# A change to a kernel

A Trainium2 kernel in raw Bass. Each change is traced through the code before it is run; then its result is given, and at the end why.

## The inputs

From the reference program:

~~~python
kernel_name = 'mk_adaln_d1_jaxref_r8_f4a0f6'
~~~

The reference program's inputs, by name, type and shape:

~~~text
L0_attn_x: float32 [2, 1024, 256]
L0_attn_Wq: float32 [256, 2048]
L0_attn_bq: float32 [2048]
L0_attn_Wk: float32 [256, 2048]
L0_attn_bk: float32 [2048]
L0_attn_Wv: float32 [256, 2048]
L0_attn_bv: float32 [2048]
L0_attn_Wo: float32 [2048, 256]
L0_attn_bo: float32 [256]
L0_ffn_wq_gate: int32 [704, 256]
L0_ffn_s_gate: float32 [704]
L0_ffn_wq_up: int32 [704, 256]
L0_ffn_s_up: float32 [704]
L0_ffn_wq_down: int32 [256, 704]
L0_ffn_s_down: float32 [256]
L0_c: float32 [2, 256]
L0_wmod: float32 [256, 1536]
~~~

## The kernel

This version passes the check below. Parts that the changes do not touch are left out, as marked.

~~~python
from contextlib import ExitStack
import numpy as np
import concourse.bass as bass
from concourse import mybir
F32 = mybir.dt.float32
F32R = mybir.dt.float32r
BF16 = mybir.dt.bfloat16
I32 = mybir.dt.int32
ALU = mybir.AluOpType
ACT = mybir.ActivationFunctionType
AX = mybir.AxisListType.X
P = 128
BATCH, SEQ, DIM = 2, 1024, 256
HEADS, DH = 16, 128
INNER = HEADS * DH
HID = 704
TOK = BATCH * SEQ
KT = DIM // P
NQ = SEQ // P
NTT = TOK // P
CH = 512
NCH = TOK // CH
HM = (HID + P - 1) // P
HLAST = HID - (HM - 1) * P
PAIRS = HEADS // 2
UNITS = 2 * BATCH
TILES = UNITS * NQ
EPS = 1e-5
SCALE = DH ** -0.5
# ... lines 30 to 32 left out
COL_BQ, COL_BK, COL_BV = 0, HEADS, 2 * HEADS
COL_C = 3 * HEADS
COL_SG = COL_C + BATCH * KT
COL_SU = COL_SG + HM
COL_SD = COL_SU + HM
NCOLS = COL_SD + KT
SROWS = NCOLS - COL_SG
MOD_SA, MOD_CA, MOD_SB, MOD_CB, MOD_GA, MOD_GB = (KT * j for j in range(6))
# ... lines 41 to 47 left out
LATE_TURNS = [("w", n) for n in range(W_EARLY)] + [("h", n) for n in range(4)] \
# ... lines 49 to 51 left out
P_BLOCKS = 18
T_GROUPS = [(t + 4) // 4 for t in ORDER]
T_FIRST = [sum(T_GROUPS[:s]) for s in range(NQ)]
T_UNIT = sum(T_GROUPS)
ALL_UNITS = PAIRS * UNITS
WQ, WK, WV, WO = range(4)
TENSOR_PLAN = """make:K0+ make:Q0+ scores:0 turn:6.0- turn:7.0- scores:1 scores:2 turn:7.1- make:P0- turn:0.0
# ... lines 59 to 61 left out
SCALAR_PLAN = """out:K0+ exp:7- turn:6.0- exp:0 split:V out:Q0+ turn:7.0- turn:7.1- high:P0- turn:0.0 exp:1 exp:2
        high:P1- high:K0+ high:Q0+ turn:1.0 out:K1+ turn:1.1 split:K exp:3 turn:2.0 exp:4 out:Q1+ turn:3.0
        split:Q exp:5 turn:3.1 turn:4.0 high:V0 high:K1+ high:V1 turn:5.0 exp:6 split:O turn:5.1 high:Q1+"""
VECTOR_PLAN = """max:0 turn:6.0- turn:7.0- turn:7.1- max:1 low:P0- add:K0+ max:2 turn:0.0 add:Q0+ low:P1- max:3
        sum:W00- turn:1.0 max:4 sum:W01- turn:1.1 turn:2.0 sum:W10- max:5 turn:3.0 sum:W11- add:K1+ turn:3.1
# ... lines 67 to 72 stand in the diff
        what, name = token.rstrip("+-").split(":")
        v = u + {"+": 1, "-": -1}.get(token[-1], 0)
        if what == "split":
            which = "QKVO".index(name)
# ... lines 77 to 82 stand in the diff
            elif v == ALL_UNITS and what in ("make", "out") and name[1] == "0":
                out.append((what, v, ("gate", "KQ".index(name[0]))))
        elif name[0] == "V":
            piece = ("v", 2 * (v // UNITS) + 1 + v % UNITS // 2, v % 2 * 2 + int(name[1]))
            if v >= 0 and piece[1] < 2 * PAIRS:
                out.append((what, v, piece))
        elif v == -1 and name[0] == "P":
            out.append((what, v, ("v", 0, 2 + int(name[1]))))
        elif 0 <= v < ALL_UNITS:
            if name[0] == "P":
                out.append((what, v, ("pv", v, int(name[1]))))
            elif name[0] == "W":
                out.append((what, v, ("wo", v, int(name[1]), int(name[2]))))
            else:
                out.append((what, v, tuple(int(x) for x in name.split("."))))
# ... lines 98 to 116 stand in the diff
        return self.count(PIECE_AT[piece] + 1, PIECES_PER_PASS)
    def rank(self, piece, more=0):
        return self.count(RANK[piece] + more, PER_PASS[piece[0]])
    def bank(self, piece):
        return PIECE_AT[piece] % 2
# ... lines 122 to 124 left out
    def tiles(self, u, step):
# ... lines 126 to 132 left out
def build(nc, x, wq, bq, wk, bk, wv, bv, wo, bo, wq_gate, s_gate, wq_up, s_up, wq_down, s_down, c, wmod,
          cos, sin, out):
    with ExitStack() as ctx:
        def sem(name):
            return ctx.enter_context(nc.semaphore(name))
        base = (nc.sbuf_base + 31) // 32 * 32
        KB = 1024
        A_HTH, A_HTL, A_Y = 0, 16 * KB, 32 * KB
        A_QK, A_V, A_PT = 48 * KB, 80 * KB, 112 * KB
        A_W, A_ROPE, A_RAW, A_P, A_SMALL = 148 * KB, 172 * KB, 188 * KB, 194 * KB, 194 * KB + 512 * P_BLOCKS
        A_WO, A_O = A_W + 12 * KB, A_W + 16 * KB
        small_at = [A_SMALL]
        def at(name, offset, shape, dt):
            return nc.alloc_sbuf_tensor_at(name, shape, dt, offset=base + offset)
        def small(name, shape, dt):
            size = int(np.prod(shape[1:])) * (2 if dt == BF16 else 4)
            t = at(name, small_at[0], shape, dt)
            small_at[0] += (size + 31) // 32 * 32
            return t
        hT_hi = at("hT_hi", A_HTH, [P, KT, TOK], F32R)
        hT_lo = at("hT_lo", A_HTL, [P, KT, TOK], F32R)
# ... lines 154 to 173 left out
        ident = small("ident", [P, P], F32)
        ident_b = small("ident_b", [P, P], BF16)
        mask_b = small("mask_b", [P, P], BF16)
        attn_bias = small("attn_bias", [P, DIM], F32)
        cols = small("cols", [P, NCOLS], F32)
# ... lines 179 to 181 left out
        mod = small("mod", [P, 6 * KT, BATCH], F32)
        sign = small("sign", [P, 2 * KT, BATCH], F32)
        magnitude = small("magnitude", [P, 2 * KT, BATCH], F32)
        bn = small("bn", [P, NTT, 6], F32)
        mv = small("mv", [P, NTT, 2], F32)
        var = small("var", [P, NTT], F32)
# ... lines 188 to 201 stand in the diff
        swapped_b = at("swapped_b", A_V + 28 * KB, [P, 2, CH], F32)
# ... lines 203 to 209 stand in the diff
        int_down = at("int_down", A_RAW, [P, KT, HID], I32)
        f_gate = at("f_gate", A_W, [P, HM, DIM], F32)
# ... lines 212 to 226 left out
        half_sgu = small("half_sgu", [P, HM], F32)
        half_sg = small("half_sg", [P, HM], F32)
# ... lines 229 to 233 left out
        ps_s = ctx.enter_context(nc.psum_tensor("ps_s", [P, 2, SEQ], F32))
        ps_t = ctx.enter_context(nc.psum_tensor("ps_t", [P, 2, CH], F32))
        ps_r = ctx.enter_context(nc.psum_tensor("ps_r", [P, 2, CH], F32))
        zeroed = sem("zeroed")
# ... lines 238 to 241 left out
        s_rows_ready = sem("s_rows_ready")
        x_ready = [sem(f"x_ready{n}") for n in range(NCH)]
        wmod_a_ready = sem("wmod_a_ready")
        wmod_b_ready = sem("wmod_b_ready")
        tables_ready = sem("tables_ready")
        raw_ready = [sem(f"raw_{x}_ready") for x in ("wq", "wk", "wv", "wo")]
        wo_all_ready = sem("wo_all_ready")
        cols_turned = sem("cols_turned")
        cols_ready = sem("cols_ready")
        tanh_ready = sem("tanh_ready")
        silu_ready = sem("silu_ready")
        mod_made = sem("mod_made")
        mod_ready = sem("mod_ready")
        var_ready = sem("var_ready")
        root_ready = sem("root_ready")
        xn_ready = sem("xn_ready")
# ... lines 258 to 265 stand in the diff
        w_hi_ready = [sem(f"{x}_hi_ready") for x in ("wq", "wk", "wv", "wo")]
        w_ready = [sem(f"{x}_ready") for x in ("wq", "wk", "wv", "wo")]
# ... lines 268 to 273 left out
        piece_made = sem("piece_made")
        y_added = sem("y_added")
# ... lines 276 to 279 left out
        qk_sum = sem("qk_sum")
# ... lines 281 to 287 left out
        gates_ready = sem("gates_ready")
        g_ready = sem("g_ready")
        ints_ready = [sem(f"int_{x}_ready") for x in ("gate", "up", "down")]
# ... lines 291 to 296 left out
        wf_ready = [sem(f"f_{x}_ready") for x in ("gate", "up", "down")]
# ... lines 298 to 316 left out
        wmod_t = wmod.rearrange("(k p) (j d) -> p k j d", p=P, d=DIM)
        w_t = [w.rearrange("(k p) n -> p k n", p=P) for w in (wq, wk, wv)]
        wo_t = wo.rearrange("(h p) n -> p h n", p=P)
        LAST = PAIRS - 1
        COLS_BANK = (0, CH, 2 * BATCH * KT)
        GROUPS4 = TOK // CH * KT
# ... lines 323 to 342 left out
        def _(sp):
            def load_w(j, n):
# ... lines 345 to 348 left out
                sp.dma_start(w_buffers[j][0], src).then_inc(raw_ready[j], 16)
            def load_x(n):
                sp.dma_start(x_in[:, 4 * n:4 * n + 4, :], x_t[:, 4 * n:4 * n + 4, :]).then_inc(x_ready[n], 16)
            def load_mod(j, part, done):
# ... lines 353 to 366 stand in the diff
            sp.dma_start(sin_sb[:, :], sin).then_inc(tables_ready, 16)
            load_w(WV, 0)
            def swap_halves(ps, piece):
                q = RANK[piece] % 2
                src, dst = rope_buffers(piece)
                sp.wait_ge(straight_ready, ps.rank(piece, 1))
                half = DH // 2
                for a, b in ((0, half), (half, 0)):
                    sp.dma_start(dst[a:a + half, q, :], src[b:b + half, q, :])\
                        .then_inc(first_swapped[RANK[piece]] if piece in FIRST_QK else swapped_ready[q], 16)
# ... lines 377 to 383 stand in the diff
                        for j, shared in ((WK, WK), (WQ, WQ), (WV, WO)):
                            sp.wait_ge(w_ready[shared], ps.passes(n))
                            load_w(j, ps.passes(n))
# ... lines 387 to 408 stand in the diff
            with sp.Fori(0, LAST) as i:
                run(Span(1, 1 + UNITS, i))
            run(Span(1 + LAST * UNITS, ALL_UNITS - 1))
            def load_x2(n):
                sp.dma_start(x2[:, 4 * n:4 * n + 4, :], x_t[:, 4 * n:4 * n + 4, :]).then_inc(x2_in_ready[n], 16)
# ... lines 414 to 427 left out
            for first, size in OUT_TILES:
                sp.wait_ge(out_ready, first + size)
                sp.dma_start(out_t[:, first:first + size, :], y[:, first:first + size, :]).then_inc(stored, 16)
            sp.wait_ge(stored, 16 * len(OUT_TILES))
# ... lines 432 to 437 stand in the diff
            pool.affine_select(out=ident[:, :], in_=ident[:, :], compare_op=ALU.not_equal, fill=1.0, base=0,
                               pattern=[[-1, P]], channel_multiplier=1).then_inc(pool_chain, 1)
# ... lines 440 to 442 left out
            pool.tensor_copy(ident_b[:, :], ident[:, :]).then_inc(consts_ready, 1)
# ... lines 444 to 462 left out
            pool.wait_ge(tables_ready, 32)
            for n, piece in enumerate(FIRST_QK):
# ... lines 465 to 474 stand in the diff
                        w_low(x, ps.passes(piece))
            run(Span(0, 1))
# ... lines 477 to 479 left out
            def residual(n):
                part = (slice(None), slice(4 * n, 4 * n + 4), slice(None))
# ... lines 482 to 528 left out
        def _(act):
# ... lines 530 to 562 left out
            def col_out(first, size, n):
                act.wait_ge(cols_turned, n)
                nc.scalar.activation(cols[:, first:first + size], ps_s[:, 0, COLS_BANK[n - 1]:COLS_BANK[n - 1] + size],
                                     ACT.Copy).then_inc(cols_ready, 1)
            def mod_out(n):
                act.wait_ge(mod_made, n + 1)
                first, last = ((MOD_SA, MOD_SB), (MOD_SB, MOD_GB + KT))[n]
                nc.scalar.activation(mod[:, first:last, :],
                                     ps_s[:, 1, CH * n:CH * n + (last - first) * BATCH].rearrange("p (j b) -> p j b", b=BATCH),
                                     ACT.Copy).then_inc(mod_ready, 1)
            def roots(n, tiles):
                act.wait_ge(var_ready, n)
                nc.scalar.activation(root[:, tiles], var[:, tiles], ACT.Sqrt).then_inc(root_ready, 1)
# ... lines 576 to 591 stand in the diff
                act.wait_ge(raw_ready[j], 16)
                w_high(j)
# ... lines 594 to 616 stand in the diff
                nc.scalar.activation(
                    turned_at(ORDER[step], k0, k1)(pT_hi),
# ... lines 619 to 635 left out
            def do(ps, what, x, piece):
                if what == "exp":
                    exponentials(ps, x, *piece)
                elif what == "turn":
                    turn_out(ps, x, *piece)
# ... lines 641 to 647 stand in the diff
                for work in ps.work(SCALAR_PLAN):
                    do(ps, *work)
# ... lines 650 to 668 left out
            def h2_out(n):
# ... lines 670 to 674 left out
                shift, gain = mod[:, MOD_SB + k, b:b + 1], mod[:, MOD_CB + k, b:b + 1]
                nc.scalar.activation(h2_32[:, n % 4, :], src, ACT.Identity, bias=shift, scale=gain)
                nc.scalar.activation(hT_hi[:, k, n // KT * CH:n // KT * CH + CH], src, ACT.Identity, bias=shift,
                                     scale=gain).then_inc(h2_hi_ready, 1)
            ending = Span(ALL_UNITS, ALL_UNITS + 1)
            work = ending.work(SCALAR_PLAN)
            for x in work:
                if x[0] != "high":
# ... lines 683 to 689 stand in the diff
            for n in range(GROUPS4 // 2):
                h2_out(n)
# ... lines 692 to 698 left out
            for n in range(NCH * HM):
# ... lines 700 to 704 left out
                nc.scalar.activation(tanh_g[0:size, n % 2, :], ps_s[0:size, n % 2, 0:CH], ACT.Tanh,
                                     scale=half_sg[0:size, m:m + 1])\
                    .then_inc(tanh_g_ready, 1)
                if n >= 1:
                    gu_high(n - 1)
# ... lines 710 to 716 stand in the diff
            linked = [0]
            def link(ins):
                linked[0] += 1
                ins.then_inc(dve_chain, 1)
                dve.wait_ge(dve_chain, linked[0])
            norms = [0]
            def norm(src, dst, tiles, tile_ready, done):
                moments(src, tiles, tile_ready)
                reciprocal_roots(tiles)
                normalise(src, dst, tiles, done)
            def moments(src, tiles, tile_ready):
                for t in tiles:
                    if t % 4 == 0:
                        tile_ready(t // 4)
                    last = nc.vector.bn_stats(bn[:, t, :], src[:, t, :])
                link(last)
                for t in tiles:
                    last = nc.vector.bn_aggr(mv[:, t, :], bn[:, t, :])
# ... lines 735 to 741 stand in the diff
                link(nc.vector.reciprocal(rstd[:, part], root[:, part]))
# ... lines 743 to 749 stand in the diff
                                                  ALU.subtract, ALU.mult)
                    if t % 4 == 3:
                        ins.then_inc(done, 1)
# ... lines 753 to 759 stand in the diff
                nc.vector.tensor_scalar(mod[part], mod[part], 1.0, None, ALU.add).then_inc(gain_ready, 1)
            gains(0)
            dve.wait_ge(cols_ready, 2)
            nc.vector.tensor_scalar(bq_s[:, :], cols[:, COL_BQ:COL_BQ + HEADS], SCALE, None, ALU.mult).then_inc(bq_ready, 1)
            def h_low(n):
                dve.wait_ge(hhi_ready, n + 1)
                part = (slice(None), n % KT, slice(n // KT * CH, n // KT * CH + CH))
                nc.vector.tensor_tensor(hT_lo[part], h32[:, n % 4, :], hT_hi[part].bitcast(F32), ALU.subtract)\
# ... lines 768 to 774 stand in the diff
                dve.wait_ge(rotated, ps.rank(piece, 1))
                nc.vector.tensor_tensor(here[:, q, :], here[:, q, :], there[:, q, :], ALU.add).then_inc(qk_sum, 1)
            def v_low(ps, piece):
                _, pb, j = piece
                dve.wait_ge(v_hi_ready, ps.rank(piece, 1))
                part = (slice(None), pb % BATCH, slice(2 * j, 2 * j + 2), slice(None))
# ... lines 781 to 804 left out
            qk_add(Span(0, 0), FIRST_QK[1])
            first_low(0)
# ... lines 807 to 837 stand in the diff
                dve.wait_ge(pT_hi_ready, ps.groups(u, step, j + 1))
                nc.vector.tensor_tensor(
                    turned_at(t, k0, k1)(pT_lo),
                    ps_t[:, (T_FIRST[step] + j) % 2, 0:(k1 - k0) * P].rearrange("p (k q) -> p k q", q=P),
                    turned_at(t, k0, k1)(pT_hi).bitcast(F32), ALU.subtract).then_inc(pT_ready, 1)
            def wo_add(ps, piece):
                _, u, chunk, j = piece
# ... lines 845 to 856 left out
            def row_max(ps, u, step):
                t = ORDER[step]
                dve.wait_ge(scores_ready, ps.tiles(u, step + 1))
                nc.vector.tensor_reduce(neg_max[:, t:t + 1], ps_s[:, step % 2, 0:(t + 1) * P], AX, ALU.max,
                                        negate=True).then_inc(max_ready, 1)
            def do(ps, what, x, piece):
                if what == "max":
# ... lines 864 to 869 stand in the diff
                for work in ps.work(VECTOR_PLAN):
                    do(ps, *work)
# ... lines 872 to 957 left out
        def _(pe):
# ... lines 959 to 969 left out
            def wait_bank(ps, piece):
                old = ps.before(piece)
                if old is None:
                    return
                if old[0] == "qk":
                    pe.wait_ge(straight_ready, ps.rank(old, 1))
                elif old[0] == "v":
                    pe.wait_ge(v_ready, ps.rank(old, 1))
                elif old[0] == "pv":
# ... lines 979 to 984 stand in the diff
                return w_hi[:, j, k, first:first + size], w_lo[:, j, k, first:first + size]
            def h_at(k, first, size):
                return hT_hi[:, k, first:first + size], hT_lo[:, k, first:first + size]
            def make(ps, piece):
                wait_bank(ps, piece)
                dst = ps_r[:, ps.bank(piece), :]
                if piece[0] == "qk":
                    _, u, which, chunk = piece
                    if u % UNITS == 0 and chunk == 0:
                        pe.wait_ge(w_ready[which], ps.passes(u // UNITS + 1))
                    for k in range(KT):
                        ins = three(dst, w_at(which, k, u % 2 * DH, DH),
                                    h_at(k, unit_batch(u) * SEQ + chunk * CH, CH), k == 0, k == KT - 1)
                elif piece[0] == "v":
# ... lines 999 to 1004 stand in the diff
                                        h_at(k, pb % BATCH * SEQ + (2 * j + s) * P, P), w_at(WV, k, 0, 2 * DH),
                                        k == 0, k == KT - 1)
                elif piece[0] == "pv":
                    _, u, chunk = piece
# ... lines 1009 to 1014 left out
                    for k in range(n_keys):
                        q0 = max(0, k - 4 * chunk) * P
                        slot, col = (k, 0) if chunk == 0 else (8 - k, q0)
# ... lines 1018 to 1023 stand in the diff
                        for k in range(KT):
                            column = mod[:, (MOD_GA, MOD_GB)[piece[1]] + k, b:b + 1]
                            ins = nc.tensor.matmul(dst[:, b * DIM + k * P:b * DIM + k * P + P],
                                                   column.broadcast_to([P, P]), ident[:, :], start=True, stop=True)
                else:
                    _, u, chunk, j = piece
# ... lines 1030 to 1033 left out
                    for s in range(2):
                        q0 = (2 * j + s) * P
                        ins = three(dst[:, s * DIM:s * DIM + DIM],
                                    (o_hi[:, chunk, q0:q0 + P], o_lo[:, chunk, q0:q0 + P]),
                                    (wo_hi[:, u % 2, :], wo_lo[:, u % 2, :]), True, True)
                ins.then_inc(piece_made, 1)
            def scores(ps, u, step):
# ... lines 1041 to 1047 stand in the diff
                    pe.wait_ge(exp_ready, ps.tiles(u, step - 1))
                if step < 2:
                    pe.wait_ge(qk_ready, ps.count(4 * u + (2 if t < 4 else 4), PER_PASS["qk"]))
# ... lines 1051 to 1055 left out
                ins = nc.tensor.matmul(ps_s[:, step % 2, t * P:t * P + P], ident_b[:, :], mask_b[:, :],
                                       start=False, stop=True)
                ins.then_inc(scores_ready, 1)
            def turn(ps, u, step, j):
# ... lines 1060 to 1066 left out
                for k in range(k0, k1):
                    at_ = (k if t < 4 else k0 + k1 - 1 - k) - k0
                    ins = nc.tensor.transpose(ps_t[:, bank, at_ * P:at_ * P + P],
                                              probs[:, (P_AT[step] + k) * P:(P_AT[step] + k) * P + P], ident[:, :])
                ins.then_inc(turned, 1)
            pe.wait_ge(consts_ready, 2)
# ... lines 1073 to 1092 stand in the diff
                k, chunk = n % KT, n // KT
                pe.wait_ge(ready, chunk + 1)
                for t in range(4):
                    ins = nc.tensor.transpose(ps_t[:, bank, t * P:t * P + P], tile(4 * chunk + t)[:, k * P:k * P + P],
                                              ident[:, :])
                ins.then_inc(done, 1)
# ... lines 1099 to 1107 stand in the diff
                make(Span(0, 0), piece)
# ... lines 1109 to 1128 stand in the diff
                elif what == "turn":
                    turn(ps, x, *piece)
# ... lines 1131 to 1266 left out
def kernel(**inputs):
# ... lines 1268 to 1272 left out
    for name, a in [(n, inputs[n]) for n in INPUTS] + [("rotary_cos", cos), ("rotary_sin", sin)]:
        a = np.ascontiguousarray(a)
        arrays[f"in_{name}"] = a
        args.append(nc.dram_tensor(f"in_{name}", a.shape, mybir.dt.from_np(a.dtype), kind="ExternalInput").ap())
# ... lines 1277 to 1280 left out
~~~

## The check

Each version is built for the chip and then run in the instruction-level simulator with its race detector on. The run must end, and the outputs must be finite and agree with the reference within bounds. A version can fail by a data race, a semaphore race, a deadlock, NaN or inf, wrong values, a read of memory that it has not written, or a refusal by the build. The simulator fills memory that was never written with NaN and refuses most reads of bytes that still belong to an earlier tile.

## Change 1, to the kernel above

~~~diff
--- before.py
+++ after.py
@@ -67,6 +67,17 @@
         turn:4.0 max:6 low:V0 add:Q1+ low:V1 max:7 turn:5.0 turn:5.1"""
 POOL_PLAN = """rotate:K0+ split:V rotate:Q0+ low:K0+ low:Q0+ rotate:K1+ split:K split:Q rotate:Q1+ low:K1+ low:Q1+
         split:O"""
+OPENING_TENSOR = """make:K0+ make:Q0+ scores:0 make:X4 make:X5 scores:1 make:X6 make:X7 scores:2 make:P0- turn:0.0 make:P1-
+        scores:3 turn:1.0 make:K1+ scores:4 turn:1.1 turn:2.0 make:Q1+ scores:5 turn:3.0 turn:3.1 make:B make:V0
+        turn:4.0 scores:6 make:V1 turn:5.0 scores:7 turn:5.1"""
+OPENING_SCALAR = """out:K0+ out:Q0+ exp:0 out:X4 out:X5 exp:1 out:X6 out:X7 high:P0- turn:0.0 exp:2 high:P1- high:K0+
+        high:Q0+ turn:1.0 out:K1+ turn:1.1 exp:3 turn:2.0 exp:4 out:Q1+ turn:3.0 exp:5 turn:3.1 turn:4.0 high:V0
+        high:K1+ high:V1 turn:5.0 exp:6 turn:5.1 high:Q1+"""
+OPENING_VECTOR = """max:0 max:1 low:P0- add:K0+ max:2 turn:0.0 add:Q0+ low:P1- max:3 turn:1.0 sum:B max:4 turn:1.1 turn:2.0
+        max:5 turn:3.0 add:K1+ turn:3.1 fill:B turn:4.0 max:6 low:V0 add:Q1+ low:V1 max:7 turn:5.0 turn:5.1"""
+OPENING_POOL = """norm:2 norm:3 low:X4 low:X5 rotate:K0+ rotate:Q0+ low:X6 low:X7 low:K0+ low:Q0+ rotate:K1+ rotate:Q1+ low:K1+
+        low:Q1+"""
+OPENING = {TENSOR_PLAN: OPENING_TENSOR, SCALAR_PLAN: OPENING_SCALAR, VECTOR_PLAN: OPENING_VECTOR, POOL_PLAN: OPENING_POOL}
 def unit_plan(plan, u):
     out = []
     for token in plan.split():
@@ -77,6 +88,12 @@
             n = v // UNITS + (which != WO)
             if v % UNITS == (0 if which == WO else 2) and n < PAIRS and v < ALL_UNITS:
                 out.append((what, which, n))
+        elif name == "B":
+            out.append((what, v, ("bias",)))
+        elif name[0] == "X":
+            out.append((what, v, ("x", int(name[1]))))
+        elif what == "norm":
+            out.append((what, v, (int(name),)))
         elif name[0] in "KQ":
             if 1 <= v < ALL_UNITS:
                 out.append((what, v, ("qk", v, int(name[0] == "K"), int(name[1]))))
@@ -98,19 +115,19 @@
     return out
 FIRST_QK = [("qk", 0, 1, 0), ("qk", 0, 0, 0), ("qk", 0, 1, 1), ("qk", 0, 0, 1)]
 FIRST_V = [("v", 0, 0), ("v", 0, 1)]
-BEFORE_LOOP = FIRST_QK + FIRST_V + [piece for what, _, piece in unit_plan(TENSOR_PLAN, 0) if what == "make"]
-PIECES = FIRST_QK + FIRST_V + [piece for u in range(ALL_UNITS + 1) for what, _, piece in unit_plan(TENSOR_PLAN, u)
-                               if what == "make"]
+BEFORE_LOOP = FIRST_QK + FIRST_V + [piece for what, _, piece in unit_plan(OPENING_TENSOR, 0) if what == "make"]
+PIECES = BEFORE_LOOP + [piece for u in range(1, ALL_UNITS + 1) for what, _, piece in unit_plan(TENSOR_PLAN, u)
+                        if what == "make"]
 PIECE_AT = {piece: n for n, piece in enumerate(PIECES)}
 RANK = {piece: sum(other[0] == piece[0] for other in PIECES[:n]) for piece, n in PIECE_AT.items()}
-PER_PASS = {"qk": 4 * UNITS, "v": 2 * UNITS, "pv": 2 * UNITS, "wo": 4 * UNITS, "gate": 0}
+PER_PASS = {"qk": 4 * UNITS, "v": 2 * UNITS, "pv": 2 * UNITS, "wo": 4 * UNITS, "gate": 0, "x": 0, "bias": 0}
 PIECES_PER_PASS = sum(PER_PASS.values())
 class Span:
     def __init__(self, first, last, i=None):
         self.i = i
         self.units = range(first, last) if i is None else range(first + UNITS, last + UNITS)
-    def work(self, plan):
-        return [x for u in self.units for x in unit_plan(plan, u)]
+    def work(self, plan, unit=None):
+        return [x for u in self.units if unit in (None, u) for x in unit_plan(plan if u else OPENING[plan], u)]
     def count(self, n, per_round):
         return n if self.i is None else self.i * per_round + (n - per_round)
     def pieces(self, piece):
@@ -188,14 +205,16 @@
         root = small("root", [P, NTT], F32)
         rstd = small("rstd", [P, NTT], F32)
         newton = small("newton", [P, NTT], F32)
+        ones = small("ones", [P, 1], F32)
         neg_max = small("neg_max", [P, NQ], F32)
         row_sum = small("row_sum", [P, 2, NQ], F32)
         inv_sum = small("inv_sum", [P, 2, NQ], F32)
         assert base + small_at[0] <= nc.sbuf_usable_end, (base + small_at[0], nc.sbuf_usable_end)
         x_in = at("x_in", A_QK, [P, NTT, DIM], F32)
         wmod_a = at("wmod_a", A_QK + 24 * KB, [P, KT, 4, DIM], F32)
-        xn = at("xn", A_PT, [P, NTT, DIM], F32)
+        xn = [at("xn", A_PT, [P, NQ, DIM], F32), at("xn_b", A_O, [P, NQ, DIM], F32)]
         h32 = at("h32", A_PT + 28 * KB, [P, 4, CH], F32)
+        h32_b = at("h32_b", A_V + 12 * KB, [P, 2, CH], F32)
         wmod_g = at("wmod_g", A_V + 8 * KB, [P, KT, 2, DIM], F32)
         wo_all = at("wo_all", A_Y, [P, HEADS, DIM], F32)
         straight_b = at("straight_b", A_V + 24 * KB, [P, 2, CH], F32)
@@ -203,7 +222,8 @@
         b_rows = at("b_rows", A_P, [3 * HEADS, P], F32)
         c_rows = at("c_rows", A_P + 512, [BATCH * KT, P], F32)
         s_rows = at("s_rows", A_P + 1024, [SROWS, P], F32)
-        bo_wide = at("bo_wide", A_P + 1536, [P, DIM], F32)
+        bias_sum = at("bias_sum", A_V + 28 * KB, [P, DIM], F32)
+        bo_wide = at("bo_wide", A_V + 29 * KB, [P, DIM], F32)
         x2 = at("x2", A_QK, [P, NTT, DIM], F32)
         int_gate = at("int_gate", A_W, [P, HM, DIM], I32)
         int_up = at("int_up", A_W + 6 * KB, [P, HM, DIM], I32)
@@ -258,8 +278,10 @@
         xn_turned = sem("xn_turned")
         hhi_ready = sem("hhi_ready")
         hT_ready = sem("hT_ready")
-        attn_bias_made = sem("attn_bias_made")
+        bias_sum_ready = sem("bias_sum_ready")
         attn_bias_ready = sem("attn_bias_ready")
+        bo_ready = sem("bo_ready")
+        rstd_ready = sem("rstd_ready")
         pool_chain = sem("pool_chain")
         dve_chain = sem("dve_chain")
         gain_ready = sem("gain_ready")
@@ -353,14 +375,25 @@
                 sp.dma_start(wmod_a[:, :, j, :], wmod_t[:, :, part, :]).then_inc(done, 16)
             sp.dma_start(c_rows[:, :], c.rearrange("b (k p) -> (b k) p", p=P)).then_inc(c_ready, 16)
             load_x(0)
-            load_x(1)
             load_mod(0, 0, wmod_a_ready)
             load_mod(1, 1, wmod_a_ready)
+            load_x(1)
             for n, src in enumerate((bq, bk, bv)):
                 sp.dma_start(b_rows[n * HEADS:n * HEADS + HEADS, :], src.rearrange("(h d) -> h d", d=DH))\
                     .then_inc(b_rows_ready, 16)
             load_w(WK, 0)
             load_w(WQ, 0)
+            sp.wait_ge(zeroed, 1)
+            for src, r0 in ((s_gate, 0), (s_up, HM)):
+                sp.dma_start(s_rows[r0:r0 + HM - 1, :], src[0:(HM - 1) * P].rearrange("(m p) -> m p", p=P))\
+                    .then_inc(s_rows_ready, 16)
+                sp.dma_start(s_rows[r0 + HM - 1:r0 + HM, 0:HLAST],
+                             src[(HM - 1) * P:HID].rearrange("(a p) -> a p", a=1)).then_inc(s_rows_ready, 16)
+            sp.dma_start(s_rows[2 * HM:SROWS, :], s_down.rearrange("(k p) -> k p", p=P)).then_inc(s_rows_ready, 16)
+            load_mod(2, 3, wmod_b_ready)
+            load_mod(3, 4, wmod_b_ready)
+            for j, part in enumerate((2, 5)):
+                sp.dma_start(wmod_g[:, :, j, :], wmod_t[:, :, part, :]).then_inc(wmod_b_ready, 16)
             load_x(2)
             load_x(3)
             sp.dma_start(cos_sb[:, :], cos).then_inc(tables_ready, 16)
@@ -377,7 +410,7 @@
             def run(ps):
                 for u in ps.units:
                     n = u // UNITS + 1
-                    qk = [piece for what, _, piece in unit_plan(TENSOR_PLAN, u) if what == "make" and piece[0] == "qk"]
+                    qk = [piece for what, _, piece in ps.work(TENSOR_PLAN, u) if what == "make" and piece[0] == "qk"]
                     for piece in qk:
                         swap_halves(ps, piece)
                     if n < PAIRS and u % UNITS == 1:
@@ -387,22 +420,11 @@
                     if n < PAIRS and u % UNITS == 2:
                         sp.wait_ge(w_ready[WV], ps.passes(n + 1))
                         load_w(WO, ps.passes(n))
-            sp.wait_ge(zeroed, 1)
-            for src, r0 in ((s_gate, 0), (s_up, HM)):
-                sp.dma_start(s_rows[r0:r0 + HM - 1, :], src[0:(HM - 1) * P].rearrange("(m p) -> m p", p=P))\
-                    .then_inc(s_rows_ready, 16)
-                sp.dma_start(s_rows[r0 + HM - 1:r0 + HM, 0:HLAST],
-                             src[(HM - 1) * P:HID].rearrange("(a p) -> a p", a=1)).then_inc(s_rows_ready, 16)
-            sp.dma_start(s_rows[2 * HM:SROWS, :], s_down.rearrange("(k p) -> k p", p=P)).then_inc(s_rows_ready, 16)
-            sp.dma_start(wo_all[:, :, :], wo_t).then_inc(wo_all_ready, 16)
-            sp.dma_start(bo_wide[:, :], bo.rearrange("(a n) -> a n", a=1).broadcast_to([P, DIM]))\
-                .then_inc(wo_all_ready, 16)
             for piece in FIRST_QK:
                 swap_halves(Span(0, 0), piece)
-            load_mod(2, 3, wmod_b_ready)
-            load_mod(3, 4, wmod_b_ready)
-            for j, part in enumerate((2, 5)):
-                sp.dma_start(wmod_g[:, :, j, :], wmod_t[:, :, part, :]).then_inc(wmod_b_ready, 16)
+            sp.dma_start(wo_all[:, :, :], wo_t).then_inc(wo_all_ready, 16)
+            sp.wait_ge(qk_sum, len(FIRST_QK))
+            sp.dma_start(bo_wide[:, :], bo.rearrange("(a n) -> a n", a=1).broadcast_to([P, DIM])).then_inc(bo_ready, 16)
             sp.wait_ge(w_ready[WV], 1)
             load_w(WO, 0)
             run(Span(0, 1))
@@ -432,6 +454,7 @@
         @block.gpsimd
         def _(pool):
             pool.memset(s_rows[:, :], 0.0).then_inc(zeroed, 1)
+            pool.memset(ones[:, :], 1.0)
             pool.memset(ident[:, :], 0.0).then_inc(pool_chain, 1)
             pool.memset(mask_b[:, :], 0.0).then_inc(pool_chain, 1)
             pool.wait_ge(pool_chain, 2)
@@ -465,10 +488,24 @@
                 buf = rope_buffers(piece)[1][:, n % 2, :]
                 pool.wait_ge(first_swapped[n], 32)
                 pool.tensor_tensor(buf, buf, sin_sb[:, piece[3] * CH:piece[3] * CH + CH], ALU.mult).then_inc(rotated, 1)
+            def normalise(n):
+                pool.wait_ge(rstd_ready, 1)
+                for t in range(4 * n, 4 * n + 4):
+                    ins = pool.tensor_scalar(xn[1][:, t - NQ, :], x_in[:, t, :], mv[:, t, 0:1], rstd[:, t:t + 1],
+                                             ALU.subtract, ALU.mult)
+                ins.then_inc(xn_ready, 1)
+            def h_low_b(n):
+                pool.wait_ge(hhi_ready, n + 1)
+                part = (slice(None), n % KT, slice(n // KT * CH, n // KT * CH + CH))
+                pool.tensor_tensor(hT_lo[part], h32_b[:, n % 2, :], hT_hi[part].bitcast(F32), ALU.subtract)                    .then_inc(hT_ready, 1)
             def run(ps):
                 for what, x, piece in ps.work(POOL_PLAN):
                     if what == "rotate":
                         rotate(ps, piece)
+                    elif what == "norm":
+                        normalise(*piece)
+                    elif what == "low" and piece[0] == "x":
+                        h_low_b(piece[1])
                     elif what == "low":
                         qk_low(ps, piece)
                     else:
@@ -576,16 +613,25 @@
             def h_out(n):
                 k, b = n % KT, n // KT // 2
                 act.wait_ge(xn_turned, n + 1)
-                if n >= 4:
-                    act.wait_ge(hT_ready, n - 3)
                 src, shift, gain = ps_t[:, n % 2, :], mod[:, k, b:b + 1], mod[:, KT + k, b:b + 1]
                 nc.scalar.activation(h32[:, n % 4, :], src, ACT.Identity, bias=shift, scale=gain)
+                nc.scalar.activation(hT_hi[:, k, n // KT * CH:n // KT * CH + CH], src, ACT.Identity, bias=shift,
+                                     scale=gain).then_inc(hhi_ready, 1)
+            def h_out_b(ps, piece):
+                n = piece[1]
+                k, b = n % KT, n // KT // 2
+                act.wait_ge(piece_made, ps.pieces(piece))
+                if n >= GROUPS4 // 2 + 2:
+                    act.wait_ge(hT_ready, n - 1)
+                src, shift, gain = ps_r[:, ps.bank(piece), :], mod[:, k, b:b + 1], mod[:, KT + k, b:b + 1]
+                nc.scalar.activation(h32_b[:, n % 2, :], src, ACT.Identity, bias=shift, scale=gain)
                 nc.scalar.activation(hT_hi[:, k, n // KT * CH:n // KT * CH + CH], src, ACT.Identity, bias=shift,
                                      scale=gain).then_inc(hhi_ready, 1)
             col_out(COL_C, BATCH * KT, 1)
             act.wait_ge(cols_ready, 1)
             nc.scalar.activation(tanh_c[:, :], cols[:, COL_C:COL_SG], ACT.Tanh, scale=0.5).then_inc(tanh_ready, 1)
-            roots(1, slice(0, NTT // 2))
+            for n in range(2):
+                roots(n + 1, slice(4 * n, 4 * n + 4))
             mod_out(0)
             col_out(0, COL_C, 2)
             for j in (WK, WQ):
@@ -594,23 +640,18 @@
             act.wait_ge(gain_ready, 1)
             for n in range(GROUPS4 // 2):
                 h_out(n)
+            col_out(COL_SG, SROWS, 3)
+            mod_out(1)
+            roots(3, slice(NTT // 2, NTT))
             act.wait_ge(bq_ready, 1)
             act.wait_ge(raw_ready[WV], 16)
             w_high(WV)
-            for n, piece in enumerate(FIRST_QK):
+            for piece in FIRST_QK:
                 qk_out(Span(0, 0), piece)
-                if n == 2:
-                    roots(2, slice(NTT // 2, NTT))
             for piece in FIRST_V:
                 v_high(Span(0, 0), piece)
-            for n, piece in enumerate(FIRST_QK):
-                if n in (1, 2):
-                    h_out(GROUPS4 // 2 + n - 1)
+            for piece in FIRST_QK:
                 qk_high(Span(0, 0), piece)
-            col_out(COL_SG, SROWS, 3)
-            for n in range(GROUPS4 // 2 + 2, GROUPS4):
-                h_out(n)
-            mod_out(1)
             def turn_out(ps, u, step, j):
                 k0, k1 = groups_of(ORDER[step])[j]
                 act.wait_ge(turned, ps.groups(u, step, j + 1))
@@ -641,7 +682,7 @@
                 elif what == "split":
                     split_weights(ps, x, piece)
                 elif what == "out":
-                    {"qk": qk_out, "gate": gate_out}[piece[0]](ps, piece)
+                    {"qk": qk_out, "gate": gate_out, "x": h_out_b}[piece[0]](ps, piece)
                 else:
                     {"qk": qk_high, "v": v_high, "pv": o_high}[piece[0]](ps, piece)
             def run(ps):
@@ -683,7 +724,7 @@
                     do(ending, *x)
             for n in range(W_EARLY):
                 w_out(n)
-            roots(3, slice(0, NTT // 2))
+            roots(4, slice(0, NTT // 2))
             for x in work:
                 if x[0] == "high":
                     do(ending, *x)
@@ -710,7 +751,7 @@
                 for what, j in BESIDE.get(n, []):
                     {"w": w_out, "h": h2_out}[what](j)
                 if n == NORM_AT + 2:
-                    roots(5, slice(NTT // 2, NTT))
+                    roots(6, slice(NTT // 2, NTT))
             gu_high(NCH * HM - 1)
         @block.vector
         def _(dve):
@@ -735,7 +776,7 @@
                 link(last)
                 part = slice(tiles[0], tiles[-1] + 1)
                 nc.vector.tensor_scalar(var[:, part], mv[:, part, 1], EPS, None, ALU.add).then_inc(var_ready, 1)
-            def reciprocal_roots(tiles):
+            def reciprocal_roots(tiles, done=None):
                 part = slice(tiles[0], tiles[-1] + 1)
                 norms[0] += 1
                 dve.wait_ge(root_ready, norms[0])
@@ -743,7 +784,11 @@
                 link(nc.vector.tensor_tensor(newton[:, part], rstd[:, part], rstd[:, part], ALU.mult))
                 link(nc.vector.tensor_tensor(newton[:, part], newton[:, part], var[:, part], ALU.mult))
                 link(nc.vector.tensor_scalar(newton[:, part], newton[:, part], -0.5, 1.5, ALU.mult, ALU.add))
-                link(nc.vector.tensor_tensor(rstd[:, part], rstd[:, part], newton[:, part], ALU.mult))
+                ins = nc.vector.tensor_tensor(rstd[:, part], rstd[:, part], newton[:, part], ALU.mult)
+                if done is None:
+                    link(ins)
+                else:
+                    ins.then_inc(done, 1)
             def normalise(src, dst, tiles, done):
                 for t in tiles:
                     ins = nc.vector.tensor_scalar(dst(t), src[:, t, :], mv[:, t, 0:1], rstd[:, t:t + 1],
@@ -753,7 +798,10 @@
             dve.wait_ge(tanh_ready, 1)
             link(nc.vector.scalar_tensor_tensor(silu_c[:, :], tanh_c[:, :], 1.0, cols[:, COL_C:COL_SG], ALU.add, ALU.mult))
             nc.vector.tensor_scalar(silu_c[:, :], silu_c[:, :], 0.5, None, ALU.mult).then_inc(silu_ready, 1)
-            norm(x_in, lambda t: xn[:, t, :], range(NTT // 2), lambda n: dve.wait_ge(x_ready[n], 16), xn_ready)
+            def x_arrived(n):
+                dve.wait_ge(x_ready[n], 16)
+            for n in range(2):
+                norm(x_in, lambda t: xn[0][:, t, :], range(4 * n, 4 * n + 4), x_arrived, xn_ready)
             def gains(n):
                 part = (slice(None), slice((MOD_CA, MOD_CB)[n], (MOD_CA, MOD_CB)[n] + KT), slice(None))
                 dve.wait_ge(mod_ready, n + 1)
@@ -768,7 +816,20 @@
                     .then_inc(hT_ready, 1)
             for n in range(GROUPS4 // 2):
                 h_low(n)
-            norm(x_in, lambda t: xn[:, t, :], range(NTT // 2, NTT), lambda n: dve.wait_ge(x_ready[n], 16), xn_ready)
+            moments(x_in, range(NTT // 2, NTT), x_arrived)
+            reciprocal_roots(range(NTT // 2, NTT), rstd_ready)
+            gains(1)
+            dve.wait_ge(cols_ready, 3)
+            nc.vector.tensor_scalar(half_sg[:, :], cols[:, COL_SG:COL_SG + HM], 0.5, None, ALU.mult)
+            nc.vector.scalar_tensor_tensor(half_sgu[:, :], cols[:, COL_SU:COL_SU + HM], 0.5, cols[:, COL_SG:COL_SG + HM],
+                                           ALU.mult, ALU.mult)
+            gates, scaled = mod[:, MOD_GA:MOD_GB + KT, :], mod[:, MOD_GB:MOD_GB + KT, :]
+            nc.vector.tensor_scalar(sign[:, :, :], gates, 0.0, 2.0, ALU.is_ge, ALU.mult)
+            link(nc.vector.scalar_tensor_tensor(magnitude[:, :, :], gates, -1.0, gates, ALU.mult, ALU.max))
+            link(nc.vector.tensor_scalar(magnitude[:, :, :], magnitude[:, :, :], 0.25, None, ALU.max))
+            link(nc.vector.scalar_tensor_tensor(gates, sign[:, :, :], -1.0, magnitude[:, :, :], ALU.add, ALU.mult))
+            nc.vector.tensor_tensor(scaled, scaled, cols[:, COL_SD:COL_SD + KT, None].broadcast_to([P, KT, BATCH]),
+                                    ALU.mult).then_inc(gates_ready, 1)
             def qk_add(ps, piece):
                 q = RANK[piece] % 2
                 here, there = rope_buffers(piece)
@@ -807,31 +868,26 @@
             cosine(3)
             qk_add(Span(0, 0), FIRST_QK[2])
             first_low(1)
-            dve.wait_ge(wo_all_ready, 32)
-            dve.wait_ge(attn_bias_made, 1)
-            nc.vector.tensor_tensor(attn_bias[:, :], ps_s[:, 0, CH:CH + DIM], bo_wide[:, :], ALU.add)\
-                .then_inc(attn_bias_ready, 1)
-            h_low(GROUPS4 // 2)
             qk_add(Span(0, 0), FIRST_QK[3])
             first_low(2)
-            h_low(GROUPS4 // 2 + 1)
             first_low(3)
-            for n in range(GROUPS4 // 2 + 2, GROUPS4):
-                h_low(n)
-            dve.wait_ge(attn_bias_ready, 1)
-            nc.vector.tensor_copy(y[:, :, :], attn_bias[:, None, :].broadcast_to([P, NTT, DIM])).then_inc(y_added, 1)
-            gains(1)
-            dve.wait_ge(cols_ready, 3)
-            nc.vector.tensor_scalar(half_sg[:, :], cols[:, COL_SG:COL_SG + HM], 0.5, None, ALU.mult)
-            nc.vector.scalar_tensor_tensor(half_sgu[:, :], cols[:, COL_SU:COL_SU + HM], 0.5, cols[:, COL_SG:COL_SG + HM],
-                                           ALU.mult, ALU.mult)
-            gates, scaled = mod[:, MOD_GA:MOD_GB + KT, :], mod[:, MOD_GB:MOD_GB + KT, :]
-            nc.vector.tensor_scalar(sign[:, :, :], gates, 0.0, 2.0, ALU.is_ge, ALU.mult)
-            link(nc.vector.scalar_tensor_tensor(magnitude[:, :, :], gates, -1.0, gates, ALU.mult, ALU.max))
-            link(nc.vector.tensor_scalar(magnitude[:, :, :], magnitude[:, :, :], 0.25, None, ALU.max))
-            link(nc.vector.scalar_tensor_tensor(gates, sign[:, :, :], -1.0, magnitude[:, :, :], ALU.add, ALU.mult))
-            nc.vector.tensor_tensor(scaled, scaled, cols[:, COL_SD:COL_SD + KT, None].broadcast_to([P, KT, BATCH]),
-                                    ALU.mult).then_inc(gates_ready, 1)
+            def bias_half():
+                dve.wait_ge(wo_all_ready, 16)
+                link(nc.vector.tensor_scalar(bias_sum[:, :], wo_all[:, HEADS // 2, :],
+                                             cols[:, COL_BV + HEADS // 2:COL_BV + HEADS // 2 + 1], None, ALU.mult))
+                for h in range(HEADS // 2 + 1, HEADS):
+                    ins = nc.vector.scalar_tensor_tensor(bias_sum[:, :], wo_all[:, h, :], cols[:, COL_BV + h:COL_BV + h + 1],
+                                                         bias_sum[:, :], ALU.mult, ALU.add)
+                    if h < HEADS - 1:
+                        link(ins)
+                ins.then_inc(bias_sum_ready, 1)
+            def bias_fill(ps, piece):
+                dve.wait_ge(piece_made, ps.pieces(piece))
+                dve.wait_ge(bo_ready, 16)
+                nc.vector.tensor_tensor(attn_bias[:, :], ps_r[:, ps.bank(piece), 0:DIM], bo_wide[:, :], ALU.add)\
+                    .then_inc(attn_bias_ready, 1)
+                dve.wait_ge(attn_bias_ready, 1)
+                nc.vector.tensor_copy(y[:, :, :], attn_bias[:, None, :].broadcast_to([P, NTT, DIM])).then_inc(y_added, 1)
             def turn_low(ps, u, step, j):
                 t = ORDER[step]
                 k0, k1 = groups_of(t)[j]
@@ -864,6 +920,10 @@
                     row_max(ps, x, *piece)
                 elif what == "turn":
                     turn_low(ps, x, *piece)
+                elif what == "sum" and piece[0] == "bias":
+                    bias_half()
+                elif what == "fill":
+                    bias_fill(ps, piece)
                 else:
                     {"qk": qk_add, "v": v_low, "pv": o_low, "wo": wo_add}[piece[0]](ps, piece)
             def run(ps):
@@ -979,6 +1039,10 @@
                     pe.wait_ge(o_ready, ps.rank(old, 1))
                 elif old[0] == "gate":
                     pe.wait_ge(g_ready, ps.rank(old, 1))
+                elif old[0] == "x":
+                    pe.wait_ge(hhi_ready, old[1] + 1)
+                elif old[0] == "bias":
+                    pe.wait_ge(attn_bias_ready, 1)
                 else:
                     pe.wait_ge(y_added, ps.rank(old, 2))
             def w_at(j, k, first, size):
@@ -999,6 +1063,8 @@
                     _, pb, j = piece
                     if pb % BATCH == 0 and j == 0:
                         pe.wait_ge(w_ready[WV], ps.passes(pb // BATCH + 1))
+                    if pb == 1 and j == 0:
+                        pe.wait_ge(hT_ready, GROUPS4)
                     for s in range(2):
                         for k in range(KT):
                             ins = three(dst[:, s * 2 * DH:s * 2 * DH + 2 * DH],
@@ -1018,6 +1084,20 @@
                         ins = three(dst[:, q0:CH], (v_hi[:, b, k, d0:d0 + DH], v_lo[:, b, k, d0:d0 + DH]),
                                     (pT_hi[:, slot, col:col + CH - q0], pT_lo[:, slot, col:col + CH - q0]),
                                     k == 0, k == n_keys - 1)
+                elif piece[0] == "x":
+                    k, chunk = piece[1] % KT, piece[1] // KT
+                    pe.wait_ge(xn_ready, chunk + 1)
+                    for t in range(4):
+                        ins = nc.tensor.transpose(dst[:, t * P:t * P + P],
+                                                  xn[1][:, 4 * chunk + t - NQ, k * P:k * P + P], ident[:, :])
+                elif piece[0] == "bias":
+                    pe.wait_ge(wo_all_ready, 16)
+                    for h in range(HEADS // 2):
+                        nc.tensor.matmul(dst[:, 0:DIM], cols[:, COL_BV + h:COL_BV + h + 1].broadcast_to([P, P]),
+                                         wo_all[:, h, :], start=h == 0, stop=False)
+                    pe.wait_ge(bias_sum_ready, 1)
+                    ins = nc.tensor.matmul(dst[:, 0:DIM], ones[:, :].broadcast_to([P, P]), bias_sum[:, :],
+                                           start=False, stop=True)
                 elif piece[0] == "gate":
                     pe.wait_ge(gates_ready, 1)
                     for b in range(BATCH):
@@ -1041,7 +1121,6 @@
                 t = ORDER[step]
                 if u * NQ + step == 0:
                     pe.wait_ge(cols_ready, 3)
-                    pe.wait_ge(attn_bias_ready, 1)
                 elif u * NQ + step == 1:
                     pe.wait_ge(mod_ready, 2)
                 else:
@@ -1073,20 +1152,21 @@
             def turn_rows(src, size, n):
                 nc.tensor.transpose(ps_s[:, 0, COLS_BANK[n]:COLS_BANK[n] + size], src[:, :], ident[0:size, 0:size])\
                     .then_inc(cols_turned, 1)
-            def modulation(n):
-                for j in ((0, 1), (2, 3, 4, 5))[n]:
+            def modulation(n, parts):
+                for j in parts:
                     for k in range(KT):
                         for kk in range(KT):
                             at_ = CH * n + (KT * (j - 2 * n) + k) * BATCH
                             src = wmod_a[:, kk, j, k * P:k * P + P] if j < 4 else wmod_g[:, kk, j - 4, k * P:k * P + P]
                             ins = nc.tensor.matmul(ps_s[:, 1, at_:at_ + BATCH], src,
                                                    silu_c[:, kk:BATCH * KT:KT], start=kk == 0, stop=kk == KT - 1)
-                ins.then_inc(mod_made, 1)
+                if parts[-1] in (1, 5):
+                    ins.then_inc(mod_made, 1)
             pe.wait_ge(c_ready, 16)
             turn_rows(c_rows, BATCH * KT, 0)
             pe.wait_ge(silu_ready, 1)
             pe.wait_ge(wmod_a_ready, 32)
-            modulation(0)
+            modulation(0, (0, 1))
             pe.wait_ge(b_rows_ready, 48)
             turn_rows(b_rows, 3 * HEADS, 1)
             def turn_tokens(tile, bank, ready, n, done):
@@ -1099,9 +1179,15 @@
             def turn_xn(n):
                 if n >= 2:
                     pe.wait_ge(hhi_ready, n - 1)
-                turn_tokens(lambda t: xn[:, t, :], n % 2, xn_ready, n, xn_turned)
+                turn_tokens(lambda t: xn[0][:, t, :], n % 2, xn_ready, n, xn_turned)
             for n in range(GROUPS4 // 2):
                 turn_xn(n)
+                if n == GROUPS4 // 2 - 2:
+                    pe.wait_ge(s_rows_ready, 80)
+                    turn_rows(s_rows, SROWS, 2)
+                    pe.wait_ge(wmod_b_ready, 64)
+                    modulation(1, (2, 3))
+            modulation(1, (4, 5))
             pe.wait_ge(w_ready[WK], 1)
             for n, piece in enumerate(FIRST_QK):
                 pe.wait_ge(hT_ready, KT * (n // 2) + KT)
@@ -1109,20 +1195,6 @@
             pe.wait_ge(w_ready[WV], 1)
             for piece in FIRST_V:
                 make(Span(0, 0), piece)
-            turn_xn(GROUPS4 // 2)
-            turn_xn(GROUPS4 // 2 + 1)
-            pe.wait_ge(cols_ready, 2)
-            pe.wait_ge(wo_all_ready, 32)
-            for h in range(HEADS):
-                ins = nc.tensor.matmul(ps_s[:, 0, CH:CH + DIM], cols[:, COL_BV + h:COL_BV + h + 1].broadcast_to([P, P]),
-                                       wo_all[:, h, :], start=h == 0, stop=h == HEADS - 1)
-            ins.then_inc(attn_bias_made, 1)
-            for n in range(GROUPS4 // 2 + 2, GROUPS4):
-                turn_xn(n)
-            pe.wait_ge(s_rows_ready, 80)
-            turn_rows(s_rows, SROWS, 2)
-            pe.wait_ge(wmod_b_ready, 64)
-            modulation(1)
             def do(ps, what, x, piece):
                 if what == "scores":
                     scores(ps, x, *piece)
~~~

### Trace

1. The diff, hunk by hunk.
 - Plans: OPENING_* strings for unit 0, new tokens B, X4..X7 and norm; `work` picks `OPENING[plan]` when u is 0.
 - PIECES: BEFORE_LOOP grows; kinds "x" and "bias" have 0 per pass.
 - Buffers: `ones`, `xn[1]` at A_O, `h32_b` at A_V+12K, `bias_sum` at A_V+28K, `bo_wide` at A_V+29K.
 - Semaphores: `bias_sum_ready`, `bo_ready`, `rstd_ready` are new; `attn_bias_made` is gone.
 - SP: s_rows and wmod loads move early, wo_all and bo_wide move after the first swaps.
 - Pool: `ones` memset, `normalise`, `h_low_b`.
 - Activation: `h_out_b` from ps_r; roots renumbered 3→4 and 5→6; col_out 3 and mod_out 1 move early.
 - Vector: two 4-tile norms, then moments for tiles 8..15, gates early, `bias_half`, `bias_fill`.
 - PE: x and bias pieces, `modulation(n, parts)`, and the scores:0 wait on attn_bias_ready removed.

2. Piece numbering. The first six are 0..5. The opening then gives K0+ 6, Q0+ 7, X4 8, X5 9, X6 10, X7 11, P0- 12, P1- 13, K1+ 14, Q1+ 15, B 16, V0 17, V1 18. A pass has 16+8+8+16 = 48 pieces, which is even, so a parity shift stays consistent through `bank`. Taking `before` as two pieces back (its lines are left out), X6 waits hhi_ready 5, P1- waits hhi_ready 8, and V1 waits attn_bias_ready 1. Each is supplied.

3. Does `hT_ready` mix engines? Vector adds 1..4 in `h_low`, then adds `rstd_ready`. Pool waits `rstd_ready` before its norms and later adds 5..8. The Trainium skill states strict FIFO for Vector, so the fourth increment precedes the fifth. Activation waits n-1, which is 5 for X6 and 6 for X7, matching the two slots of h32_b. `xn_ready` goes 1, 2 from Vector and 3, 4 from Pool in the same way.

4. Roots. var_ready and root_ready reach 1 and 2 for the two small norms and 3 for tiles 8..15, so the ending numbers 4 and 6 are the old ones plus one. That agrees.

5. PSUM setup. Row turns land at ps_s bank 0 columns 0 and 8 and bank 1; modulation lands in banks 2 and 3. `parts[-1] in (1, 5)` gives mod_made 1 then 2. s_rows_ready gets 5*16 = 80 and wmod_b_ready 4*16 = 64. scores:0 still waits cols_ready 3, and nothing of the bias lives in ps_s now.

6. Bias. bias_sum[k,n] sums heads 8..15, and ones.T @ bias_sum adds over k, while PE covers heads 0..7 in the same accumulation group. The value is right. bo_wide at byte 109K sits on swapped_b, and SP waits qk_sum 4 first. y overlays wo_all, and the fill waits for piece B, which follows every read of wo_all. `ones` precedes the Pool work behind consts_ready, for which PE waits.

7. x_in tiles 8..15 occupy 56..64K and Pool now reads them during the opening. Does Activation's FIRST_QK `qk_high` write there? The q/k layout is in left-out lines. The unit-1 writes, high:K0+ onward, follow high:P1-, whose piece follows X7 and so both norms. The unit-0 part stays undecided on the printed lines.

8. Now compare each opening plan with what the general plan emitted for u = 0. W and pv pieces with v = -1 drop out, and turn:6.0-, 7.0- and 7.1- drop out too. For split tokens the rule is `n = v // UNITS + (which != WO)` with `v % UNITS == (0 if which == WO else 2)`. For K, Q, V at v = 0 the condition 0 == 2 fails, so nothing is emitted. For O at v = 0: n = 0 + 0 = 0, 0 % 4 == 0, 0 < 8, 0 < 32, so `("split", WO, 0)` was emitted. SCALAR_PLAN has it after exp:6 and POOL_PLAN has it last.

9. Does the opening keep it? OPENING_SCALAR ends `high:V1 turn:5.0 exp:6 turn:5.1 high:Q1+`, with no split:O. OPENING_POOL ends `rotate:Q1+ low:K1+ low:Q1+`, also without it. The printed early Activation calls of w_high are for WK, WQ and WV. No hunk adds a WO split. Left-out lines are unchanged, so a replacement there would have made two splits in the passing version. The raw load `load_w(WO, 0)` still arrives, but nothing splits it.

10. Who waits for it? In SP's `run`, at u % UNITS == 1, the loop `for j, shared in ((WK, WK), (WQ, WQ), (WV, WO))` does `sp.wait_ge(w_ready[shared], ps.passes(n))`. In the Fori the body is traced with u = 5, n = 2, and on i = 0 the count is 0 + 2 - 1 = 1. So SP needs w_ready[WO] ≥ 1 while the machine is in unit 1. The matching increment was the dropped unit-0 split.

11. Could a later split supply the 1? The next O split is at unit 4 of the trip, after units 2 and 3 on both engines. Those need K and Q pieces whose halves are swapped by SP in `swap_halves`, and SP stands at the unit-1 wait. Pool's `rotate` for the next unit's pieces then never gets its swapped data, Vector's `add` stalls behind it, and Activation never reaches unit 4. The cycle is closed. Without that wait, wo_hi for pair 0 would also be unwritten for the W pieces.

12. Weighing. The missing split:O stops SP in the first trip of the loop on every schedule. The q/k overlap of step 7 is only possible, since its layout is not printed. The new bank waits, the semaphore counts and the bias arithmetic close. The forecast is a hang in unit 1, with SP waiting for w_ready[WO].

Verdict before the run: it deadlocks (chance of passing: 4 in 100).

### Result

The version deadlocked.

~~~text
DeadlockException: Deadlock detected!
simulate(): machine quiescent with 23 timeline(s) still parked — deadlock:
  core 0 I-214: parked on SemWait { wait: SyncWait { sync_type: semaphore, id: 153, ant_name: Some("straight_ready"), wait_mode: sem_ge_reg, wait_value: None, wait_reg: Some("SP_tmp_211") }, receive_overhead_ns: 0 }
  core 0 I-2226: parked on SemWait { wait: SyncWait { sync_type: semaphore, id: 151, ant_name: Some("piece_made"), wait_mode: sem_ge_reg, wait_value: None, wait_reg: Some("DVE_tmp_2223") }, receive_overhead_ns: 7 }
  core 0 I-3712: parked on SemWait { wait: SyncWait { sync_type: semaphore, id: 144, ant_name: Some("wo_ready"), wait_mode: sem_ge_reg, wait_value: None, wait_reg: Some("PE_tmp_3709") }, receive_overhead_ns: 29 }
[cut]
~~~

## Trying a fix

Step 9 found it: neither opening plan keeps `split:O`. The message shows the Tensor engine's wait on `wo_ready` (semaphore 144, register-held), while SP waits on `straight_ready` (153) and Vector on `piece_made` (151). Both engines' splits must return; the message is cut.

~~~diff
--- before.py
+++ after.py
@@ -73,9 +73,9 @@
 OPENING_SCALAR = """out:K0+ out:Q0+ exp:0 out:X4 out:X5 exp:1 out:X6 out:X7 high:P0- turn:0.0 exp:2 high:P1- high:K0+
         high:Q0+ turn:1.0 out:K1+ turn:1.1 exp:3 turn:2.0 exp:4 out:Q1+ turn:3.0 exp:5 turn:3.1 turn:4.0 high:V0
-        high:K1+ high:V1 turn:5.0 exp:6 turn:5.1 high:Q1+"""
+        high:K1+ high:V1 turn:5.0 exp:6 split:O turn:5.1 high:Q1+"""
 OPENING_VECTOR = """max:0 max:1 low:P0- add:K0+ max:2 turn:0.0 add:Q0+ low:P1- max:3 turn:1.0 sum:B max:4 turn:1.1 turn:2.0
         max:5 turn:3.0 add:K1+ turn:3.1 fill:B turn:4.0 max:6 low:V0 add:Q1+ low:V1 max:7 turn:5.0 turn:5.1"""
 OPENING_POOL = """norm:2 norm:3 low:X4 low:X5 rotate:K0+ rotate:Q0+ low:X6 low:X7 low:K0+ low:Q0+ rotate:K1+ rotate:Q1+ low:K1+
-        low:Q1+"""
+        low:Q1+ split:O"""
 OPENING = {TENSOR_PLAN: OPENING_TENSOR, SCALAR_PLAN: OPENING_SCALAR, VECTOR_PLAN: OPENING_VECTOR, POOL_PLAN: OPENING_POOL}
 def unit_plan(plan, u):
~~~

Both tokens return to their old places after `exp:6` and at the end of Pool's plan, so the WO high and low parts of pair 0 are made once and `wo_ready` gets its first count. No buffer or semaphore is added. The remaining risk is the unprinted q/k layout against Pool's reads of `x_in`, or a later fault hidden by the hang; the opening already ran without a reported race. Chance of passing: 85 in 100.

The patched version passed the check.

The pass confirms that restoring both `split:O` tokens cures the hang, and the simulator reports no race between the reads of `x_in` and the q/k writes, the point that the forecast left open; the patched version was not run on a chip. The patch gives up no part of the change. The two tokens were not tried one at a time, and their exact places in the plans are not shown to be needed.

## Why change 1 failed

The rule is the code's own: every semaphore count that an engine waits for needs an increment that can be reached without passing that wait. Before the change unit 0 was expanded from the same plan strings as the later units, so the filter in `unit_plan` supplied the first O split to both engines. Replacing those strings removed that protection. A chip would hang too; the Trainium skill's page on debugging hangs lists unsatisfiable semaphore waits among the causes (not run).

The trace in hindsight. The verdict of a deadlock was right. Steps 8 and 9 decided it. Step 11 is false in "SP stands at the unit-1 wait", and step 12 in "SP waiting for w_ready[WO]": the message has SP on another semaphore, and in `run` SP does the swaps of a unit before its `w_ready` waits. Step 11's "Vector's `add` stalls behind it" does not match either: the message has Vector waiting for a piece from PE, while the printed part of `qk_add` waits for `rotated`. The stall spreads from PE and not from SP's missing swaps. The name `wo_ready` in the message is that of `w_ready[WO]`, so the missing count is the one that the trace named, with PE as the engine that stops on it. The line with PE's wait and the line in which a split raises that semaphore are left out; the message and the passing patch stand in for them. Step 10 answered "who waits" with SP alone and did not follow PE's wo piece; its count also rests on `passes`, which is left out. The patched version leaves the q/k question of step 7 as it was, and the checker found no race there; step 2's `before` also rested on unseen lines.

To carry over. When a special plan replaces the general one for the first unit, expand both for that unit and compare every token that survives the filters. For each dropped one, find the increments it carried and every engine that waits for them.
